# A change to a kernel

A Trainium2 kernel in Tile for eight cores. Each change is traced through the code before it is run; then its result is given, and at the end why.

## The inputs

From the reference program:

~~~python
kernel_name = 'mk_sandwich_d1_jaxref_r4_fad10a'
~~~

The reference program's inputs, by name, type and shape, before any split over the cores:

~~~text
L0_attn_x: bfloat16 [4, 1024, 256]
L0_attn_Wc_down: bfloat16 [256, 128]
L0_attn_Wq_up: bfloat16 [128, 256]
L0_attn_Wkv_up: bfloat16 [128, 32]
L0_attn_Wc_proj: bfloat16 [256, 256]
L0_ffn_centroids: bfloat16 [8, 256]
L0_ffn_ln_g: bfloat16 [8, 256]
L0_ffn_ln_b: bfloat16 [8, 256]
L0_ffn_W1: bfloat16 [8, 256, 1024]
L0_ffn_b1: bfloat16 [8, 1024]
L0_ffn_W2: bfloat16 [8, 1024, 256]
L0_ffn_b2: bfloat16 [8, 256]
~~~

## The kernel

This version passes the check below.

~~~python
import contextlib
import numpy as np
from concourse import mybir
import concourse.bass as bass
from concourse.libnrt import ArmIdentity
from concourse.kernels.custom_comms.operand import get_peer_info
dt = mybir.dt
AF = mybir.ActivationFunctionType
ALU = mybir.AluOpType
ET = mybir.EngineType
AX = mybir.AxisListType
F32, F16, BF = dt.float32, dt.float16, dt.bfloat16
EPS = 1e-5
GROUPS = [[0, 1], [2, 3]]
CAP = 64
NOV = 3
RANGE2 = 256.0
HIGH = 100000
def input_shard_spec():
    return {"L0_attn_x": (("core_a", "core_b"), None, None)}
def _tables():
    p = np.arange(128)
    ident = np.eye(128)
    upper = (p[:, None] < p[None, :]).astype(np.float64)
    ones = np.ones((128, 128))
    iota = np.tile(np.arange(896)[None], (128, 1))
    blocks = np.zeros((128, 512))
    for e in range(8):
        blocks[e, 64 * e:64 * e + 64] = 1
    cols = np.stack([p + 128 * s for s in range(5)] + [0 * p, 640 + (p % 64), 0 * p, 0 * p, 0 * p], 1)
    const_d = np.tile((512 - 64 - 64 * np.arange(8))[None], (128, 1))
    t16 = np.concatenate([ident, upper, ones, iota, blocks, cols, const_d, p[:, None]], 1).astype(np.float16)
    offs = {}
    o = 0
    for n, w in (("ident", 128), ("upper", 128), ("ones", 128), ("iota", 896), ("blocks", 512), ("cols", 10), ("const_d", 8), ("pcol", 1)):
        offs[n] = (o, w)
        o += w
    tok = np.array([2 * (i % 64) + i // 64 for i in range(128)])
    mask = np.stack([(tok[:, None] <= 2 * np.arange(64)[None] + a) for a in range(2)]).astype(np.float16) * np.float16(65504)
    tok2 = np.concatenate([tok, tok + 128])
    mask2 = np.stack([np.where(tok2[None] <= 2 * p[:, None] + a, 0.0, -1e30) for a in range(2)]).astype(np.float32)
    return t16, offs, mask, mask2
def kernel(tc, ins, outs):
    nc = tc.nc
    out = outs[0]
    x = ins["L0_attn_x"]
    t16, offs, mask_np, mask2_np = _tables()
    d_t16 = nc.inline_tensor(t16, name="k_t16")
    d_mask = nc.inline_tensor(mask_np, name="k_mask")
    d_mask2 = nc.inline_tensor(mask2_np, name="k_mask2")
    with contextlib.ExitStack() as es:
        cst = es.enter_context(tc.tile_pool(name="cst", bufs=1))
        wk = es.enter_context(tc.tile_pool(name="wk", bufs=2))
        pp = es.enter_context(tc.tile_pool(name="pp", bufs=13))
        ps_s = es.enter_context(tc.tile_pool(name="ps_s", bufs=2, space=bass.MemoryType.PSUM))
        ps_v = es.enter_context(tc.tile_pool(name="ps_v", bufs=1, space=bass.MemoryType.PSUM))
        ps_w = es.enter_context(tc.tile_pool(name="ps_w", bufs=2, space=bass.MemoryType.PSUM))
        pro_es = contextlib.ExitStack()
        pro = pro_es.enter_context(tc.tile_pool(name="pro", bufs=1))
        def psum_v(dtype=F32):
            return ps_v.tile([128, 1024 if dtype == F32 else 2048], dtype, name="v", tag="v")
        PVs = [None, None]
        def psum_s():
            return ps_s.tile([128, 2, 512], F32, name="s", tag="s")
        def psum_w(dtype=F32):
            return ps_w.tile([128, 512 if dtype == F32 else 1024], dtype, name="w", tag="w")
        xt = pro.tile([128, 4, 2, 256], BF, name="xt")
        def load_x(j, eng):
            eng.dma_start(out=xt[:, j], in_=x[0, 256 * j:256 * j + 256, :].rearrange("(p s) d -> p s d", s=2))
        T16 = cst.tile([128, t16.shape[1]], F16, name="T16")
        wc = cst.tile([128, 2, 128], BF, name="wc")
        wq = cst.tile([128, 256], BF, name="wq")
        wkv = cst.tile([128, 32], BF, name="wkv")
        load_x(0, nc.sync)
        load_x(1, nc.scalar)
        nc.scalar.dma_start(out=T16[:, 0:384], in_=d_t16[:, 0:384])
        nc.gpsimd.dma_start(out=wkv[:], in_=ins["L0_attn_Wkv_up"][:, :])
        nc.gpsimd.dma_start(out=wq[:], in_=ins["L0_attn_Wq_up"][:, :])
        nc.scalar.dma_start(out=wc[:], in_=ins["L0_attn_Wc_down"].rearrange("(k p) l -> p k l", p=128))
        nc.scalar.preload_act_table_set("natural_log_exp_and_others")
        load_x(2, nc.sync)
        load_x(3, nc.sync)
        pid = nc.partition_id([ET.PE, ET.SP])
        par = pid % 2
        mask = cst.tile([128, 64], F16, name="mask")
        xo = cst.tile([128, 4, 256], BF, name="xo")
        mask2 = pro.tile([128, 256], F32, name="mask2")
        wp = cst.tile([128, 2, 256], BF, name="wp")
        cen = cst.tile([8, 256], BF, name="cen")
        lng = cst.tile([128, 256], BF, name="lng")
        lnb = cst.tile([128, 256], BF, name="lnb")
        b2 = cst.tile([128, 256], BF, name="b2")
        b1 = cst.tile([128, 1024], BF, name="b1")
        W1 = cst.tile([128, 8, 2, 1024], BF, name="W1")
        W2 = cst.tile([128, 8, 8, 256], BF, name="W2")
        mhalf = cst.tile([128, 8], F32, name="mhalf")
        nc.gpsimd.memset(mhalf[:], -0.5)
        wqp = cst.tile([128, 16, 32], BF, name="wqp")
        wkp = cst.tile([128, 4, 32], BF, name="wkp")
        v_sb = cst.tile([128, 8, 32], F16, name="v_sb")
        def zero(t):
            nc.gpsimd.memset(t.bitcast(dt.uint32), 0)
        zero(wkp[:].rearrange("p r c -> p (r c)"))
        zero(wqp[:].rearrange("p r c -> p (r c)"))
        nc.gpsimd.tensor_copy(out=wkp[:, :, 0:16], in_=wkv[:, 0:16].unsqueeze(1).to_broadcast([128, 4, 16]))
        nc.gpsimd.tensor_copy(out=wqp[:, :, 0:16], in_=wq[:].rearrange("p (h d) -> p h d", h=16))
        zero(v_sb[:].rearrange("p r c -> p (r c)"))
        nc.gpsimd.memset(v_sb[:, :, 0:1], 1.0)
        for tile_ in (b2, lng, lnb, b1):
            zero(tile_[:])
        nc.sync.dma_start(out=mask[:], in_=d_mask[bass.ds(par, 1)].rearrange("o p c -> (o p) c"))
        nc.sync.dma_start(out=xo[:], in_=x[0].rearrange("(j p s) d -> s p j d", j=4, s=2)[bass.ds(par, 1)].rearrange("o p j d -> p (o j) d"))
        nc.sync.dma_start(out=wp[:], in_=ins["L0_attn_Wc_proj"].rearrange("(k p) n -> p k n", p=128))
        nc.sync.dma_start(out=cen[:], in_=ins["L0_ffn_centroids"][:, :])
        nc.sync.dma_start(out=T16[:, 384:], in_=d_t16[:, 384:])
        for dst, key in ((lng, "ln_g"), (lnb, "ln_b"), (b2, "b2"), (b1, "b1")):
            nc.sync.dma_start(out=dst[0:8], in_=ins["L0_ffn_" + key][:, :])
        for e in range(0, 8, 2):
            nc.sync.dma_start(out=W1[:, e:e + 2], in_=ins["L0_ffn_W1"][e:e + 2].rearrange("e (k p) f -> p e k f", p=128))
        for e in range(0, 8, 2):
            nc.sync.dma_start(out=W2[:, e:e + 2], in_=ins["L0_ffn_W2"][e:e + 2].rearrange("e (k p) d -> p e k d", p=128))
        nc.sync.dma_start(out=mask2[:], in_=d_mask2[bass.ds(par, 1)].rearrange("o p c -> (o p) c"))
        def tab(n, rows=128):
            o, w = offs[n]
            return T16[0:rows, o:o + w]
        ident, upper, ones = tab("ident"), tab("upper"), tab("ones")
        kbias = cst.tile([128, 1], F32, name="kbias")
        nc.vector.tensor_reduce(out=kbias[:], in_=ident.rearrange("p (r c) -> p r c", r=4)[:, :, 16:17].rearrange("p r c -> p (r c)"), axis=AX.X, op=ALU.add)
        sel32 = cst.tile([128, 1], F32, name="sel32")
        nc.vector.tensor_reduce(out=sel32[:], in_=ident.rearrange("p (r c) -> p r c", r=4)[:, :, 0:16], axis=AX.XY, op=ALU.add)
        sel = cst.tile([128, 1], BF, name="sel")
        nc.vector.tensor_copy(out=sel[:], in_=sel32[:])
        ident32 = cst.tile([128, 128], F32, name="ident32")
        nc.gpsimd.tensor_copy(out=ident32[:], in_=ident)
        identb = cst.tile([8, 8], BF, name="identb")
        nc.gpsimd.tensor_copy(out=identb[:], in_=T16[0:8, 0:8])
        xn = pro.tile([128, 4, 2, 256], F16, name="xn")
        xnT = pro.tile([128, 2, 4, 256], F16, name="xnT")
        latT = pro.tile([128, 4, 256], F16, name="latT")
        kT = cst.tile([128, 1024], F16, name="kT")
        qT = cst.tile([128, 4, 512], F16, name="qT")
        sqk = pro.tile([32, 1024], BF, name="sqk")
        sqq = pro.tile([128, 4, 512], BF, name="sqq")
        mv1 = cst.tile([128, 4, 2, 2], F32, name="mv1")
        rs1 = cst.tile([128, 4, 2], F32, name="rs1")
        latv = latT[:].rearrange("l j t -> l (j t)").rearrange("l (b c) -> l b c", c=128)
        def rsqrt(dst, src, on_act):
            if on_act:
                nc.scalar.activation(dst, src, AF.Ln)
                nc.scalar.activation(dst, dst, AF.Exp, scale=-0.5)
            else:
                n = src.shape[-1]
                nc.gpsimd.tensor_tensor(out=dst, in0=src, in1=mhalf[:, 0:n], op=ALU.pow)
        def copy(dst, src, on_act):
            if on_act:
                nc.scalar.copy(out=dst, in_=src)
            else:
                nc.vector.tensor_copy(out=dst, in_=src)
        def pro_stats(j, on_act):
            st = wk.tile([128, 2, 6], F32, name="st")
            for s in range(2):
                nc.vector.bn_stats(out=st[:, s], in_=xt[:, j, s])
            for s in range(2):
                nc.vector.bn_aggr(out=mv1[:, j, s], in_=st[:, s])
            nc.vector.tensor_scalar(rs1[:, j], mv1[:, j, :, 1], EPS, None, op0=ALU.add)
            rsqrt(rs1[:, j], rs1[:, j], on_act)
        def pro_norm(j):
            for s in range(2):
                nc.vector.tensor_scalar(xn[:, j, s], xt[:, j, s], mv1[:, j, s, 0:1], rs1[:, j, s:s + 1], op0=ALU.subtract, op1=ALU.mult)
        def pro_xT(j, act):
            pT = psum_w(F16)
            for k in range(2):
                for s in range(2):
                    nc.tensor.transpose(pT[:, (2 * k + s) * 128:(2 * k + s) * 128 + 128], xn[:, j, s, 128 * k:128 * k + 128], ident)
            for k in range(2):
                src = pT[:, 256 * k:256 * k + 256].rearrange("p (s h c) -> p h s c", s=2, h=2)
                dst = xnT[:, k, j].rearrange("p (h s c) -> p h s c", h=2, s=2)
                copy(dst, src, act and k == 0)
        def pro_lat(j, act):
            pl = psum_w()
            for k in range(2):
                nc.tensor.matmul(pl[:, 0:256], wc[:, k], xnT[:, k, j], start=(k == 0), stop=(k == 1))
            copy(latT[:, j], pl[:, 0:256], act)
        def pro_kv(j, act):
            pk = psum_w()
            nc.tensor.matmul(pk[:, 0:256], wkp[:].rearrange("p r c -> p (r c)"), latT[:, j], start=True, stop=True)
            for h in range(2):
                nc.tensor.matmul(pk[:, 256 + 16 * h:272 + 16 * h], latT[:, j, 128 * h:128 * h + 128], wkv[:, 16:32], start=True, stop=True)
            nc.vector.tensor_scalar(kT[:, 256 * j:256 * j + 256], pk[:, 0:256], kbias[:], None, op0=ALU.add)
            copy(v_sb[:, 2 * j:2 * j + 2, 1:17], pk[:, 256:288].rearrange("p (h c) -> p h c", h=2), act)
        def pro_q(jj, hg, act):
            pq = psum_w()
            for i in range(2):
                g = 2 * hg + i
                nc.tensor.matmul(pq[:, 256 * i:256 * i + 256], wqp[:, 4 * g:4 * g + 4].rearrange("p h c -> p (h c)"),
                                 latv[:, 4 * jj:4 * jj + 4, bass.ds(par * 64, 64)], start=True, stop=True)
            copy(qT[:, 2 * hg:2 * hg + 2, 256 * jj:256 * jj + 256], pq[:, 0:512].rearrange("p (g c) -> p g c", g=2), act)
        def squares_k():
            nc.vector.tensor_tensor(out=sqk[:], in0=kT[0:32], in1=kT[0:32], op=ALU.mult)
        def squares_q(jj):
            nc.vector.tensor_tensor(out=sqq[:, :, 256 * jj:256 * jj + 256], in0=qT[:, :, 256 * jj:256 * jj + 256], in1=qT[:, :, 256 * jj:256 * jj + 256], op=ALU.mult)
        def chunks(grp):
            q0, w = 128 * grp[0], 128 * len(grp)
            for kb in range(2 * grp[-1] + 2):
                c0 = max(q0, 64 * kb)
                n = q0 + w - c0
                gpc = 2 if n > 128 else 4
                for g0 in range(0, 4, gpc):
                    for rp in range(2):
                        yield kb, c0, n, gpc, g0, rp
        def score_exp(P, ch):
            kb, c0, n, gpc, g0, rp = ch
            sc = psum_s()
            for gi in range(gpc):
                for ri in range(2):
                    r = 2 * rp + ri
                    nc.tensor.matmul(sc[:, ri, gi * n:(gi + 1) * n], kT[32 * r:32 * r + 32, 128 * kb:128 * kb + 128],
                                     qT[32 * r:32 * r + 32, g0 + gi, c0:c0 + n], start=True, stop=True)
            nc.scalar.activation(P[:, :, 0:gpc * n], sc[:, :, 0:gpc * n], AF.Exp, scale=0.25)
        def newP():
            return pp.tile([128, 2, 512], F16, name="P", tag="P")
        def diag_mask(P, ch):
            kb, c0, n, gpc, g0, rp = ch
            if c0 == 64 * kb:
                pview = P[:, :, 0:gpc * n].rearrange("p r (g c) -> p r g c", g=gpc)
                nc.vector.tensor_tensor(out=pview[:, :, :, 0:64], in0=pview[:, :, :, 0:64],
                                        in1=mask[:].unsqueeze(1).unsqueeze(1).to_broadcast([128, 2, gpc, 64]), op=ALU.min)
        def add_values(pair, grp):
            q0 = 128 * grp[0]
            kb, c0, n, gpc, g0, _ = pair[0][1]
            gi_ = GROUPS.index(grp)
            if PVs[gi_] is None:
                PVs[gi_] = psum_v()[:].rearrange("p (g c) -> p g c", g=4)
            PV = PVs[gi_]
            for gi in range(gpc):
                g = g0 + gi
                for rp in range(2):
                    for ri in range(2):
                        r = 2 * rp + ri
                        nc.tensor.matmul(PV[32 * r:32 * r + 32, g, c0 - q0:c0 - q0 + n], v_sb[:, kb], pair[rp][0][:, ri, gi * n:(gi + 1) * n],
                                         start=(kb == 0 and g % 2 == 0), stop=(kb == 2 * grp[-1] + 1), skip_group_check=True)
        cT = cst.tile([128, 2, 8], BF, name="cT")
        gT = cst.tile([128, 2, 8], F32, name="gT")
        bT = cst.tile([128, 2, 8], F32, name="bT")
        def small_tables():
            pc = psum_w(BF)
            for k in range(2):
                for i, src in enumerate((cen, lng, lnb)):
                    nc.tensor.transpose(pc[:, 16 * i + 8 * k:16 * i + 8 * k + 8], src[0:8, 128 * k:128 * k + 128], identb[:])
            for i, dst in enumerate((cT, gT, bT)):
                nc.vector.tensor_copy(out=dst[:], in_=pc[:, 16 * i:16 * i + 16].rearrange("p (k e) -> p k e", k=2))
        def pairs(grp):
            chs = list(chunks(grp))
            return [(chs[i], chs[i + 1]) for i in range(0, len(chs), 2)]
        for j in range(2):
            pro_stats(j, True)
        pro_norm(0)
        pro_norm(1)
        pro_xT(0, True)
        pro_xT(1, True)
        pro_lat(0, True)
        pro_lat(1, True)
        pro_kv(0, True)
        pro_q(0, 0, True)
        pro_kv(1, True)
        pro_q(0, 1, True)
        side = []
        for j in (2, 3):
            pro_stats(j, False)
            side.append(lambda j=j: (pro_norm(j), pro_xT(j, False)))
        for j in (2, 3):
            side.append(lambda j=j: pro_lat(j, False))
        for j in (2, 3):
            side.append(lambda j=j: pro_kv(j, False))
        side.append(lambda: (pro_q(1, 0, False), squares_k()))
        side.append(lambda: (pro_q(1, 1, False), squares_q(0), squares_q(1)))
        side.append(small_tables)
        pend = []
        with tc.manual_schedule(engines={ET.PE}), tc.high_priority(offset=HIGH):
            for pair in pairs(GROUPS[0]):
                for ch in pair:
                    P = newP()
                    score_exp(P, ch)
                    pend.append((P, ch))
        for piece in side:
            piece()
        pn = psum_w()
        for j in range(4):
            for g in range(4):
                nc.tensor.matmul(pn[:, j:j + 1], sqq[:, g, 128 * j:128 * j + 128], sel[:], start=(g == 0), stop=(g == 3))
        for kb in range(8):
            nc.tensor.matmul(pn[:, 4 + kb:5 + kb], sqk[:, 128 * kb:128 * kb + 128], sel[0:32], start=True, stop=True)
        nm = wk.tile([128, 2], F32, name="nm")
        nc.vector.tensor_reduce(out=nm[:, 0:1], in_=pn[:, 0:4], axis=AX.X, op=ALU.max)
        nc.vector.tensor_reduce(out=nm[:, 1:2], in_=pn[:, 4:12], axis=AX.X, op=ALU.max)
        pnt = psum_w()
        for i in range(2):
            nc.tensor.transpose(pnt[0:1, 128 * i:128 * i + 128], nm[:, i:i + 1], ident32[:])
        nmr = wk.tile([1, 2], F32, name="nmr")
        nc.vector.tensor_reduce(out=nmr[:], in_=pnt[0:1, 0:256].rearrange("p (a b) -> p a b", a=2), axis=AX.X, op=ALU.max)
        safe = cst.tile([1, 1], dt.int32, name="safe")
        nc.vector.tensor_scalar(safe[:], nmr[:, 0:1], nmr[:, 1:2], RANGE2, op0=ALU.mult, op1=ALU.is_le)
        ok = nc.values_load(safe[0:1, 0:1], engines=[ET.PE, ET.Activation, ET.DVE, ET.Pool, ET.SP], min_val=0, max_val=1)
        with tc.If(ok == 0):
            for j in range(4):
                mrow = wk.tile([128, 4, 128], F16, name="mrow", bufs=1)
                nc.vector.memset(mrow[:], 0.0)
                nk = 256 * (j + 1)
                for h in range(16):
                    g, r = h // 4, h % 4
                    sf = psum_s()[:].rearrange("p a b -> p (a b)")
                    for o in range(0, nk, 512):
                        n = min(512, nk - o)
                        nc.tensor.matmul(sf[:, o:o + n], qT[32 * r:32 * r + 32, g, 128 * j:128 * j + 128], kT[32 * r:32 * r + 32, o:o + n], start=True, stop=True)
                    nc.vector.tensor_tensor(out=sf[:, nk - 256:nk], in0=sf[:, nk - 256:nk], in1=mask2[:], op=ALU.add)
                    nc.vector.tensor_reduce(out=mrow[:, g, 32 * r + 16:32 * r + 17], in_=sf[:, 0:nk], axis=AX.X, op=ALU.max, negate=True)
                pm = psum_w(F16)
                for g in range(4):
                    nc.tensor.transpose(pm[:, 128 * g:128 * g + 128], mrow[:, g], ident)
                nc.vector.tensor_tensor(out=qT[:, :, 128 * j:128 * j + 128], in0=pm[:, 0:512].rearrange("p (g c) -> p g c", g=4),
                                        in1=qT[:, :, 128 * j:128 * j + 128], op=ALU.add)
            for P, ch in pend:
                score_exp(P, ch)
        pro_es.close()
        late = es.enter_context(tc.tile_pool(name="late", bufs=1))
        by_logical = {}
        for k in range(128):
            a = ArmIdentity(k, n=128)
            by_logical[a.logical] = a
        W1x = late.tile([128, NOV, 2, 1024], BF, name="W1x")
        W2x = late.tile([128, NOV, 8, 256], BF, name="W2x")
        c32 = cst.tile([128, 10], F32, name="c32")
        tail = [False]
        flip = [0]
        wn = [0]
        spare = []
        def evac(dst, src, relu=False):
            flip[0] ^= 1
            if tail[0] and flip[0]:
                if relu:
                    nc.scalar.activation(dst, src, AF.Relu)
                else:
                    nc.scalar.copy(out=dst, in_=src)
            elif relu:
                nc.vector.tensor_scalar(dst, src, 0.0, None, op0=ALU.max)
            else:
                nc.vector.tensor_copy(out=dst, in_=src)
        def work():
            wn[0] += 1
            if tail[0] and wn[0] % 3:
                if not spare:
                    sc = psum_s()
                    spare.extend([sc[:, 0], sc[:, 1]])
                return spare.pop(0)
            return psum_w()
        nsl = 512 + CAP * NOV
        ne = CAP * NOV
        V = [{}, {}]
        def front(gi_, grp):
            nt = len(grp)
            PV = PVs[gi_]
            small = psum_v if tail[0] else psum_w
            G = f"g{gi_}"
            t_sb = cst.tile([128, nt, 256], F32, name="t_" + G)
            xln = cst.tile([128, nt, 256], F16, name="xln_" + G)
            xn4 = cst.tile([128, nt, 256], F16, name="xn4_" + G)
            OH = cst.tile([128, nt, 8], F16, name="OH_" + G)
            cc = cst.tile([128, nt], F32, name="cc_" + G)
            idx = cst.tile([128, nt], F32, name="idx_" + G)
            yu = wk.tile([128, 4, 256], F16, name="yu", bufs=1)
            for hb in range(2):
                if tail[0] and hb == 0:
                    nc.scalar.mul(out=yu[:, 0:2], in_=PV[:, 0:2], mul=1.0 / 256)
                else:
                    nc.vector.tensor_scalar(yu[:, 2 * hb:2 * hb + 2], PV[:, 2 * hb:2 * hb + 2], 1.0 / 256, None, op0=ALU.mult)
            yield
            pu = small(F16)
            for t in range(nt):
                for g in range(4):
                    nc.tensor.transpose(pu[:, 512 * t + 128 * g:512 * t + 128 * g + 128], yu[:, g, 128 * t:128 * t + 128], ident)
            puv = pu[:, 0:512 * nt].rearrange("p (t h c) -> p t h c", t=nt, c=32)
            rden = wk.tile([128, nt, 16], F32, name="rden", bufs=1)
            nc.vector.reciprocal(rden[:], puv[:, :, :, 0])
            y = wk.tile([128, nt, 16, 16], F16, name="y", bufs=1)
            nc.vector.tensor_tensor(out=y[:], in0=puv[:, :, :, 1:17], in1=rden[:].unsqueeze(3).to_broadcast([128, nt, 16, 16]), op=ALU.mult)
            yield
            yield
            py = small(F16)
            for t in range(nt):
                for k in range(2):
                    o = 128 * (2 * t + k)
                    nc.tensor.transpose(py[:, o:o + 128], y[:, t, 8 * k:8 * k + 8].rearrange("p h d -> p (h d)"), ident)
            yT = wk.tile([128, 2 * nt, 128], F16, name="yT", bufs=1)
            evac(yT[:], py[:, 0:256 * nt].rearrange("p (a c) -> p a c", c=128))
            yield
            pr = small()
            st2 = wk.tile([128, nt, 6], F32, name="st2")
            mv2 = wk.tile([128, nt, 2], F32, name="mv2")
            rs2 = wk.tile([128, nt], F32, name="rs2")
            for t in range(nt):
                for k in range(2):
                    nc.tensor.matmul(pr[:, 256 * t:256 * t + 256], yT[:, 2 * t + k], wp[:, k], start=(k == 0), stop=(k == 1))
            for t in range(nt):
                nc.vector.bn_stats(out=st2[:, t], in_=pr[:, 256 * t:256 * t + 256])
                nc.vector.bn_aggr(out=mv2[:, t], in_=st2[:, t])
            nc.vector.tensor_scalar(rs2[:], mv2[:, :, 1], EPS, None, op0=ALU.add)
            rsqrt(rs2[:], rs2[:], tail[0])
            yield
            yield
            st3 = wk.tile([128, nt, 6], F32, name="st3")
            mv3 = wk.tile([128, nt, 2], F32, name="mv3")
            ve3 = wk.tile([128, 2, nt], F32, name="ve3")
            rs3 = wk.tile([128, 2, nt], F32, name="rs3")
            for t, j in enumerate(grp):
                nc.vector.scalar_tensor_tensor(t_sb[:, t], pr[:, 256 * t:256 * t + 256], rs2[:, t:t + 1], xo[:, j], op0=ALU.mult, op1=ALU.add)
                nc.vector.bn_stats(out=st3[:, t], in_=t_sb[:, t])
                nc.vector.bn_aggr(out=mv3[:, t], in_=st3[:, t])
            nc.gpsimd.tensor_tensor(out=cc[:], in0=mv2[:, :, 0], in1=rs2[:], op=ALU.mult)
            nc.vector.tensor_scalar(ve3[:, 0], mv3[:, :, 1], EPS, None, op0=ALU.add)
            nc.vector.tensor_scalar(ve3[:, 1], mv3[:, :, 1], 1.0 + EPS, EPS * EPS, op0=ALU.mult, op1=ALU.add)
            rsqrt(rs3[:].rearrange("p a t -> p (a t)"), ve3[:].rearrange("p a t -> p (a t)"), tail[0])
            yield
            yield
            for t in range(nt):
                nc.vector.tensor_scalar(xln[:, t], t_sb[:, t], mv3[:, t, 0:1], rs3[:, 0, t:t + 1], op0=ALU.subtract, op1=ALU.mult)
            for t in range(nt):
                nc.gpsimd.tensor_scalar(xn4[:, t], t_sb[:, t], mv3[:, t, 0:1], rs3[:, 1, t:t + 1], op0=ALU.subtract, op1=ALU.mult)
            yield
            px = small(F16)
            for t in range(nt):
                for k in range(2):
                    o = 128 * (2 * t + k)
                    nc.tensor.transpose(px[:, o:o + 128], xln[:, t, 128 * k:128 * k + 128], ident)
            xT = wk.tile([128, 4, 128], F16, name="xT", bufs=1)
            evac(xT[:], px[:, 0:512].rearrange("p (a c) -> p a c", a=4))
            yield
            plg = small()
            for t in range(nt):
                for k in range(2):
                    nc.tensor.matmul(plg[:, 8 * t:8 * t + 8], xT[:, 2 * t + k], cT[:, k], start=(k == 0), stop=(k == 1))
            lg = wk.tile([128, nt, 8], F32, name="lg")
            nc.vector.tensor_copy(out=lg[:], in_=plg[:, 0:8 * nt].rearrange("p (t e) -> p t e", e=8))
            ix = wk.tile([128, nt, 8], dt.uint32, name="ix")
            mx = wk.tile([128, nt, 8], F32, name="mx")
            for t in range(nt):
                nc.vector.max(out=mx[:, t], in_=lg[:, t])
            for t in range(nt):
                nc.vector.max_index(out=ix[:, t], in_max=mx[:, t], in_values=lg[:, t])
            nc.vector.tensor_copy(out=idx[:], in_=ix[:, :, 0])
            for t in range(nt):
                nc.vector.tensor_scalar(OH[:, t], tab("iota")[:, 0:8], idx[:, t:t + 1], None, op0=ALU.is_equal)
            yield
            yield
            prk = small()
            for t in range(nt):
                for t2 in range(t):
                    nc.tensor.matmul(prk[:, 8 * t:8 * t + 8], ones, OH[:, t2], start=(t2 == 0), stop=False)
                nc.tensor.matmul(prk[:, 8 * t:8 * t + 8], upper, OH[:, t], start=(t == 0), stop=True)
            for t in range(nt):
                nc.tensor.matmul(prk[:, 8 * nt:8 * nt + 8], ones, OH[:, t], start=(t == 0), stop=(t == nt - 1))
            slot = cst.tile([128, nt], F32, name="slot_" + G)
            rk = wk.tile([128, 2, nt], F32, name="rk")
            tmp = wk.tile([128, nt, 8], F32, name="tmp")
            nc.vector.tensor_tensor(out=tmp[:], in0=OH[:], in1=prk[:, 0:8 * nt].rearrange("p (t e) -> p t e", e=8), op=ALU.mult)
            nc.vector.tensor_reduce(out=rk[:, 0], in_=tmp[:], axis=AX.X, op=ALU.add)
            cnt = wk.tile([128, 8], F32, name="cnt")
            nc.vector.tensor_copy(out=cnt[:], in_=prk[:, 8 * nt:8 * nt + 8])
            novf = wk.tile([128, 8], F32, name="novf")
            nc.vector.tensor_scalar(novf[:], cnt[:], float(CAP), None, op0=ALU.is_gt)
            for k in range(2, NOV + 1):
                nc.vector.scalar_tensor_tensor(novf[:], cnt[:], float(CAP * k), novf[:], op0=ALU.is_gt, op1=ALU.add)
            incl = wk.tile([128, 8], F32, name="incl")
            nc.vector.tensor_tensor_scan(incl[:], ones[:, 0:8], novf[:], 0.0, op0=ALU.mult, op1=ALU.add)
            exi = cst.tile([1, 8], dt.int32, name="exi_" + G)
            exc = wk.tile([128, NOV, 8], F32, name="exc")
            exf = cst.tile([128, NOV], F32, name="exf_" + G)
            nc.vector.tensor_tensor(out=exc[:], in0=incl[:].unsqueeze(1).to_broadcast([128, NOV, 8]),
                                    in1=tab("iota")[:, 0:NOV].unsqueeze(2).to_broadcast([128, NOV, 8]), op=ALU.is_le)
            nc.vector.tensor_reduce(out=exf[:], in_=exc[:], axis=AX.X, op=ALU.add)
            nc.vector.tensor_scalar(exf[:], exf[:], 7.0, None, op0=ALU.min)
            nc.vector.tensor_copy(out=exi[:, 0:NOV], in_=exf[0:1])
            for k in range(NOV):
                ex = nc.sync.value_load(exi[0:1, k:k + 1], min_val=0, max_val=7)
                nc.sync.dma_start(out=W1x[:, k], in_=ins["L0_ffn_W1"][bass.ds(ex, 1)].rearrange("o (k p) f -> p (o k) f", p=128))
                nc.sync.dma_start(out=W2x[:, k], in_=ins["L0_ffn_W2"][bass.ds(ex, 1)].rearrange("o (k p) d -> p (o k) d", p=128))
            V[gi_].update(locals())
            dd = wk.tile([128, 8], F32, name="dd")
            nc.vector.tensor_tensor(out=dd[:], in0=incl[:], in1=novf[:], op=ALU.subtract)
            nc.vector.scalar_tensor_tensor(dd[:], dd[:], float(CAP), tab("const_d"), op0=ALU.mult, op1=ALU.add)
            tmp2 = wk.tile([128, nt, 8], F32, name="tmp2")
            nc.vector.tensor_tensor(out=tmp2[:], in0=OH[:], in1=dd[:].unsqueeze(1).to_broadcast([128, nt, 8]), op=ALU.mult)
            nc.vector.tensor_reduce(out=rk[:, 1], in_=tmp2[:], axis=AX.X, op=ALU.add)
            nc.vector.scalar_tensor_tensor(slot[:], rk[:, 0], float(CAP), rk[:, 1], op0=ALU.is_ge, op1=ALU.mult)
            nc.vector.tensor_tensor(out=slot[:], in0=slot[:], in1=rk[:, 0], op=ALU.add)
            nc.vector.scalar_tensor_tensor(slot[:], idx[:], float(CAP), slot[:], op0=ALU.mult, op1=ALU.add)
            V[gi_].update(locals())
            yield
        def dispatch(gi_, grp):
            nt = len(grp)
            v = V[gi_]
            slot, exf, xn4 = v["slot"], v["exf"], v["xn4"]
            Pm = late.tile([128, nt, nsl], F16, name="Pm")
            for t in range(nt):
                nc.vector.tensor_scalar(Pm[:, t], tab("iota")[:, 0:nsl], slot[:, t:t + 1], None, op0=ALU.is_equal)
            oho = late.tile([128, NOV, CAP], F16, name="oho")
            nc.vector.tensor_tensor(out=oho[:], in0=exf[:].unsqueeze(2).to_broadcast([128, NOV, CAP]),
                                    in1=tab("pcol").unsqueeze(1).to_broadcast([128, NOV, CAP]), op=ALU.is_equal)
            ohf = oho[:].rearrange("p k c -> p (k c)")
            yield
            yield
            xs = late.tile([128, 2, nsl], F16, name="xs")
            for k in range(2):
                pd = work()
                for t in range(nt):
                    nc.tensor.matmul(pd[:, 0:512], xn4[:, t, 128 * k:128 * k + 128], Pm[:, t, 0:512], start=(t == 0), stop=(t == nt - 1))
                for e in range(8):
                    if tail[0] and k == 0:
                        nc.scalar.activation(xs[:, k, 64 * e:64 * e + 64], pd[:, 64 * e:64 * e + 64], AF.Identity, bias=bT[:, k, e:e + 1], scale=gT[:, k, e:e + 1])
                    else:
                        nc.vector.tensor_scalar(xs[:, k, 64 * e:64 * e + 64], pd[:, 64 * e:64 * e + 64], gT[:, k, e:e + 1], bT[:, k, e:e + 1], op0=ALU.mult, op1=ALU.add)
                yield
            ne = CAP * NOV
            pg = work()
            for k in range(2):
                nc.tensor.matmul(pg[:, ne * k:ne * k + ne], lng[:, 128 * k:128 * k + 128], ohf, start=True, stop=True)
            gx = wk.tile([128, 2 * ne], F32, name="gx", bufs=1)
            evac(gx[:], pg[:, 0:2 * ne])
            pd = work()
            for k in range(2):
                for t in range(nt):
                    nc.tensor.matmul(pd[:, ne * k:ne * k + ne], xn4[:, t, 128 * k:128 * k + 128], Pm[:, t, 512:nsl], start=(t == 0), stop=(t == nt - 1))
            xe = wk.tile([128, 2 * ne], F32, name="xe", bufs=1)
            nc.vector.tensor_tensor(out=xe[:], in0=pd[:, 0:2 * ne], in1=gx[:], op=ALU.mult)
            pb = work()
            for k in range(2):
                nc.tensor.matmul(pb[:, ne * k:ne * k + ne], lnb[:, 128 * k:128 * k + 128], ohf, start=True, stop=True)
            nc.vector.tensor_tensor(out=xs[:, :, 512:nsl], in0=pb[:, 0:2 * ne].rearrange("p (k c) -> p k c", k=2), in1=xe[:].rearrange("p (k c) -> p k c", k=2), op=ALU.add)
            yield
            V[gi_].update(locals())
        def begin(gi_):
            V[gi_]["hT"] = late.tile([128, 8, nsl], F16, name="hT")
            V[gi_]["ysb"] = late.tile([128, 6, 256], F16, name="ysb", bufs=2)
        def fixed(gi_, grp):
            v = V[gi_]
            xs, hT, ysb = v["xs"], v["hT"], v["ysb"]
            for f in range(8):
                ph = work()
                nc.tensor.matmul(ph[:, 0:512], b1[:, 128 * f:128 * f + 128], tab("blocks"), start=True, stop=False, skip_group_check=True)
                for e in range(8):
                    for k in range(2):
                        nc.tensor.matmul(ph[:, 64 * e:64 * e + 64], W1[:, e, k, 128 * f:128 * f + 128], xs[:, k, 64 * e:64 * e + 64],
                                         start=False, stop=(k == 1), skip_group_check=True)
                    if e == 3:
                        yield
                evac(hT[:, f, 0:512], ph[:, 0:512], relu=True)
                yield
            for ep in range(4):
                py2 = work()
                nc.tensor.matmul(py2[:, 0:256], tab("blocks")[:, 128 * ep:128 * ep + 128], b2[:], start=True, stop=False, skip_group_check=True)
                for f in range(8):
                    for i in range(2):
                        e = 2 * ep + i
                        nc.tensor.matmul(py2[64 * i:64 * i + 64, 0:256], hT[:, f, 64 * e:64 * e + 64], W2[:, e, f], start=False, stop=(f == 7), skip_group_check=True)
                    if f == 3:
                        yield
                evac(ysb[:, ep], py2[:, 0:256])
                yield
        def extra(gi_, grp):
            v = V[gi_]
            xs, hT, ysb, ohf = v["xs"], v["hT"], v["ysb"], v["ohf"]
            for f0 in range(0, 8, 2):
                ph = work()
                for f in range(f0, f0 + 2):
                    o = ne * (f - f0)
                    nc.tensor.matmul(ph[:, o:o + ne], b1[:, 128 * f:128 * f + 128], ohf, start=(f == f0), stop=False, skip_group_check=True)
                    for b in range(NOV):
                        for k in range(2):
                            nc.tensor.matmul(ph[:, o + 64 * b:o + 64 * b + 64], W1x[:, b, k, 128 * f:128 * f + 128], xs[:, k, 512 + 64 * b:576 + 64 * b],
                                             start=False, stop=(k == 1), skip_group_check=True)
                evac(hT[:, f0:f0 + 2, 512:nsl], ph[:, 0:2 * ne].rearrange("p (f c) -> p f c", f=2), relu=True)
                yield
            for b0 in range(0, NOV, 2):
                nb = min(2, NOV - b0)
                py2 = work()
                nc.tensor.matmul(py2[0:64 * nb, 0:256], ohf[:, 64 * b0:64 * (b0 + nb)], b2[:], start=True, stop=False, skip_group_check=True)
                for f in range(8):
                    for i in range(nb):
                        o = 512 + 64 * (b0 + i)
                        nc.tensor.matmul(py2[64 * i:64 * i + 64, 0:256], hT[:, f, o:o + 64], W2x[:, b0 + i, f], start=False, stop=(f == 7), skip_group_check=True)
                evac(ysb[0:64 * nb, 4 + b0 // 2], py2[0:64 * nb, 0:256])
            yield
        def unsort(gi_, grp):
            nt = len(grp)
            v = V[gi_]
            slot = v["slot"]
            psl = work()
            for t in range(nt):
                dg = wk.tile([128, 128], F16, name="dg")
                nc.vector.tensor_scalar(dg[:], ident, slot[:, t:t + 1], None, op0=ALU.mult)
                nc.tensor.matmul(psl[:, 128 * t:128 * t + 128], ones, dg[:], start=True, stop=True)
            srow = late.tile([128, 128 * nt], F16, name="srow", bufs=2)
            evac(srow[:], psl[:, 0:128 * nt])
            PT = late.tile([128, 6, 128 * nt], F16, name="PT", bufs=2)
            for s in range(4):
                nc.vector.tensor_scalar(PT[:, s], srow[:], c32[:, s:s + 1], None, op0=ALU.is_equal)
            nc.vector.tensor_scalar(PT[:, 4], srow[:], c32[:, 4:5], None, op0=ALU.is_equal)
            nc.vector.tensor_scalar(PT[0:64, 5], srow[0:64], c32[0:64, 6:7], None, op0=ALU.is_equal)
            yield
            V[gi_].update(locals())
        def finish(gi_, grp):
            nt = len(grp)
            G = f"g{gi_}"
            v = V[gi_]
            PT, ysb, xln, cc, t_sb = v["PT"], v["ysb"], v["xln"], v["cc"], v["t_sb"]
            og = cst.tile([128, nt, 256], BF, name="og_" + G)
            pm = work()
            mv4 = wk.tile([128, nt, 2], F32, name="mv4")
            rs4 = wk.tile([128, nt], F32, name="rs4")
            c4 = wk.tile([128, nt], F32, name="c4")
            for t in range(nt):
                dst = pm[:, 256 * t:256 * t + 256]
                nc.tensor.matmul(dst, ident, xln[:, t], start=True, stop=False)
                for s in range(5):
                    nc.tensor.matmul(dst, PT[:, s, 128 * t:128 * t + 128], ysb[:, s], start=False, stop=False)
                nc.tensor.matmul(dst, PT[0:64, 5, 128 * t:128 * t + 128], ysb[0:64, 5], start=False, stop=True)
            st4 = wk.tile([128, nt, 6], F32, name="st4")
            for t in range(nt):
                nc.vector.bn_stats(out=st4[:, t], in_=pm[:, 256 * t:256 * t + 256])
                nc.vector.bn_aggr(out=mv4[:, t], in_=st4[:, t])
            nc.vector.tensor_scalar(rs4[:], mv4[:, :, 1], EPS, None, op0=ALU.add)
            rsqrt(rs4[:], rs4[:], tail[0])
            yield
            yield
            nc.vector.tensor_tensor(out=c4[:], in0=mv4[:, :, 0], in1=rs4[:], op=ALU.mult)
            nc.vector.tensor_tensor(out=c4[:], in0=c4[:], in1=cc[:], op=ALU.add)
            w4 = wk.tile([128, nt, 256], F32, name="w4", bufs=1)
            for t in range(nt):
                nc.vector.tensor_scalar(w4[:, t], pm[:, 256 * t:256 * t + 256], rs4[:, t:t + 1], c4[:, t:t + 1], op0=ALU.mult, op1=ALU.subtract)
                nc.vector.tensor_tensor(out=og[:, t], in0=w4[:, t], in1=t_sb[:, t], op=ALU.add)
            yield
            every = evs[gi_]
            with tc.collective(replica_groups=[list(range(8))], shared_outs=[every[:]], sems=1, alternate_barrier_sems=True) as col:
                (recv,) = col.sems
                for arm in tc.SwitchCoreId([ET.Pool], n=128):
                    r = arm.logical % 8
                    root = by_logical[arm.logical - r]
                    if r != 0:
                        pi = get_peer_info(arm.pa, root.pa)
                        col.remote_dma(every[:, r].rearrange("p t d -> p (t d)"), og[:].rearrange("p t d -> p (t d)"), remote_sem=recv, pid=pi.peer_pid, routing_id=pi.peer_routing_id, dma_engine_mask=pi.peer_dma_mask)
                    else:
                        col.wait_entry_barrier(synchronizes=[every[:]])
                        tot = sum(bin(get_peer_info(by_logical[arm.logical + k].pa, root.pa).peer_dma_mask).count("1") for k in range(1, 8))
                        col.wait_inc(recv, tot, acquire=[every[:]])
            ov = out.rearrange("b (j p s) d -> p b s j d", j=4, s=2)
            oeng = nc.scalar if gi_ else nc.sync
            for t, j in enumerate(grp):
                oeng.dma_start(out=ov[:, 0, 0, j], in_=og[:, t])
            for r in range(1, 8):
                (oeng if r % 2 else nc.sync).dma_start(out=ov[:, r // 2, r % 2, grp[0]:grp[-1] + 1], in_=every[:, r])
        evs = []
        for i, grp in enumerate(GROUPS):
            if i == 0:
                every = late.tile([128, 8, len(grp), 256], BF, name="every")
                zero(every[:].rearrange("p r t d -> p (r t d)"))
            evs.append(every)
        nc.vector.tensor_copy(out=c32[:], in_=tab("cols"))
        A, B = GROUPS
        fA = front(0, A)
        with tc.manual_schedule(engines={ET.PE}), tc.high_priority(offset=HIGH):
            for P, ch in pend:
                diag_mask(P, ch)
            doneA = [(pend[i], pend[i + 1]) for i in range(0, len(pend), 2)]
            doneB = []
            for pair in pairs(B):
                cur = []
                for ch in pair:
                    P = newP()
                    score_exp(P, ch)
                    diag_mask(P, ch)
                    cur.append((P, ch))
                    if doneA:
                        add_values(doneA.pop(0), A)
                        if not doneA:
                            next(fA)
                if not doneA and doneB:
                    add_values(doneB.pop(0), B)
                doneB.append(tuple(cur))
            while doneB:
                add_values(doneB.pop(0), B)
        def run(*gens):
            for g in gens:
                for _ in g:
                    pass
        run(fA, dispatch(0, A))
        tail[0] = True
        begin(0)
        run(extra(0, A), fixed(0, A))
        with tc.high_priority(offset=HIGH):
            run(front(1, B))
        begin(1)
        with tc.high_priority(offset=HIGH // 2):
            run(dispatch(1, B))
        with tc.high_priority(offset=HIGH // 4):
            run(unsort(0, A), finish(0, A))
        run(fixed(1, B), extra(1, B), unsort(1, B), finish(1, B))
~~~

## The check

Each version is built for the chip and then run in the instruction-level simulator with its race detector on. The run must end, and the outputs must be finite and agree with the reference within bounds. A version can fail by a data race, a semaphore race, a deadlock, NaN or inf, wrong values, a read of memory that it has not written, or a refusal by the build. The simulator fills memory that was never written with NaN and refuses most reads of bytes that still belong to an earlier tile. Tile gives a tile its slot at its first write; tiles of one tag take their slots in the order in which the code first writes them, while other ready work may be reordered; a deadlock over slots is found when the kernel is built.

## Change 1, to the kernel above

~~~diff
--- before.py
+++ after.py
@@ -16,6 +16,7 @@
 NOV = 3
 RANGE2 = 256.0
 HIGH = 100000
+AHEAD = 2
 def input_shard_spec():
     return {"L0_attn_x": (("core_a", "core_b"), None, None)}
 def _tables():
@@ -124,16 +125,6 @@
             o, w = offs[n]
             return T16[0:rows, o:o + w]
         ident, upper, ones = tab("ident"), tab("upper"), tab("ones")
-        kbias = cst.tile([128, 1], F32, name="kbias")
-        nc.vector.tensor_reduce(out=kbias[:], in_=ident.rearrange("p (r c) -> p r c", r=4)[:, :, 16:17].rearrange("p r c -> p (r c)"), axis=AX.X, op=ALU.add)
-        sel32 = cst.tile([128, 1], F32, name="sel32")
-        nc.vector.tensor_reduce(out=sel32[:], in_=ident.rearrange("p (r c) -> p r c", r=4)[:, :, 0:16], axis=AX.XY, op=ALU.add)
-        sel = cst.tile([128, 1], BF, name="sel")
-        nc.vector.tensor_copy(out=sel[:], in_=sel32[:])
-        ident32 = cst.tile([128, 128], F32, name="ident32")
-        nc.gpsimd.tensor_copy(out=ident32[:], in_=ident)
-        identb = cst.tile([8, 8], BF, name="identb")
-        nc.gpsimd.tensor_copy(out=identb[:], in_=T16[0:8, 0:8])
         xn = pro.tile([128, 4, 2, 256], F16, name="xn")
         xnT = pro.tile([128, 2, 4, 256], F16, name="xnT")
         latT = pro.tile([128, 4, 256], F16, name="latT")
@@ -256,6 +247,16 @@
             pro_stats(j, True)
         pro_norm(0)
         pro_norm(1)
+        kbias = cst.tile([128, 1], F32, name="kbias")
+        nc.vector.tensor_reduce(out=kbias[:], in_=ident.rearrange("p (r c) -> p r c", r=4)[:, :, 16:17].rearrange("p r c -> p (r c)"), axis=AX.X, op=ALU.add)
+        sel32 = cst.tile([128, 1], F32, name="sel32")
+        nc.vector.tensor_reduce(out=sel32[:], in_=ident.rearrange("p (r c) -> p r c", r=4)[:, :, 0:16], axis=AX.XY, op=ALU.add)
+        sel = cst.tile([128, 1], BF, name="sel")
+        nc.vector.tensor_copy(out=sel[:], in_=sel32[:])
+        ident32 = cst.tile([128, 128], F32, name="ident32")
+        nc.gpsimd.tensor_copy(out=ident32[:], in_=ident)
+        identb = cst.tile([8, 8], BF, name="identb")
+        nc.gpsimd.tensor_copy(out=identb[:], in_=T16[0:8, 0:8])
         pro_xT(0, True)
         pro_xT(1, True)
         pro_lat(0, True)
@@ -275,15 +276,33 @@
         side.append(lambda: (pro_q(1, 0, False), squares_k()))
         side.append(lambda: (pro_q(1, 1, False), squares_q(0), squares_q(1)))
         side.append(small_tables)
-        pend = []
+        A, B = GROUPS
+        pairsA, pairsB = pairs(A), pairs(B)
+        def scored(pair):
+            res = []
+            for ch in pair:
+                P = newP()
+                score_exp(P, ch)
+                diag_mask(P, ch)
+                res.append((P, ch))
+            return tuple(res)
+        def attend(todo, grp):
+            prev = None
+            for pair in todo:
+                cur = scored(pair)
+                if prev:
+                    add_values(prev, grp)
+                prev = cur
+            return prev
         with tc.manual_schedule(engines={ET.PE}), tc.high_priority(offset=HIGH):
-            for pair in pairs(GROUPS[0]):
-                for ch in pair:
-                    P = newP()
-                    score_exp(P, ch)
-                    pend.append((P, ch))
+            last = attend(pairsA, A)
         for piece in side:
             piece()
+        ahead = []
+        with tc.manual_schedule(engines={ET.PE}), tc.high_priority(offset=HIGH):
+            add_values(last, A)
+            for pair in pairsB[:AHEAD]:
+                ahead.append(scored(pair))
         pn = psum_w()
         for j in range(4):
             for g in range(4):
@@ -319,8 +338,11 @@
                     nc.tensor.transpose(pm[:, 128 * g:128 * g + 128], mrow[:, g], ident)
                 nc.vector.tensor_tensor(out=qT[:, :, 128 * j:128 * j + 128], in0=pm[:, 0:512].rearrange("p (g c) -> p g c", g=4),
                                         in1=qT[:, :, 128 * j:128 * j + 128], op=ALU.add)
-            for P, ch in pend:
-                score_exp(P, ch)
+            add_values(attend(pairsA, A), A)
+            for pair in ahead:
+                for P, ch in pair:
+                    score_exp(P, ch)
+                    diag_mask(P, ch)
         pro_es.close()
         late = es.enter_context(tc.tile_pool(name="late", bufs=1))
         by_logical = {}
@@ -513,11 +535,9 @@
                 pd = work()
                 for t in range(nt):
                     nc.tensor.matmul(pd[:, 0:512], xn4[:, t, 128 * k:128 * k + 128], Pm[:, t, 0:512], start=(t == 0), stop=(t == nt - 1))
-                for e in range(8):
-                    if tail[0] and k == 0:
-                        nc.scalar.activation(xs[:, k, 64 * e:64 * e + 64], pd[:, 64 * e:64 * e + 64], AF.Identity, bias=bT[:, k, e:e + 1], scale=gT[:, k, e:e + 1])
-                    else:
-                        nc.vector.tensor_scalar(xs[:, k, 64 * e:64 * e + 64], pd[:, 64 * e:64 * e + 64], gT[:, k, e:e + 1], bT[:, k, e:e + 1], op0=ALU.mult, op1=ALU.add)
+                nc.vector.tensor_tensor(out=xs[:, k, 0:512].rearrange("p (e c) -> p e c", e=8), in0=pd[:, 0:512].rearrange("p (e c) -> p e c", e=8),
+                                        in1=gT[:, k].unsqueeze(2).to_broadcast([128, 8, 64]), op=ALU.mult)
+                nc.vector.tensor_tensor(out=xs[:, k, 0:512], in0=xs[:, k, 0:512], in1=bx[:, k], op=ALU.add)
                 yield
             ne = CAP * NOV
             pg = work()
@@ -664,29 +684,16 @@
                 zero(every[:].rearrange("p r t d -> p (r t d)"))
             evs.append(every)
         nc.vector.tensor_copy(out=c32[:], in_=tab("cols"))
-        A, B = GROUPS
+        bx = late.tile([128, 2, 512], F16, name="bx")
+        nc.gpsimd.tensor_copy(out=bx[:].rearrange("p k (e c) -> p k e c", e=8), in_=bT[:].unsqueeze(3).to_broadcast([128, 2, 8, 64]))
         fA = front(0, A)
+        next(fA)
         with tc.manual_schedule(engines={ET.PE}), tc.high_priority(offset=HIGH):
-            for P, ch in pend:
-                diag_mask(P, ch)
-            doneA = [(pend[i], pend[i + 1]) for i in range(0, len(pend), 2)]
-            doneB = []
-            for pair in pairs(B):
-                cur = []
-                for ch in pair:
-                    P = newP()
-                    score_exp(P, ch)
-                    diag_mask(P, ch)
-                    cur.append((P, ch))
-                    if doneA:
-                        add_values(doneA.pop(0), A)
-                        if not doneA:
-                            next(fA)
-                if not doneA and doneB:
-                    add_values(doneB.pop(0), B)
-                doneB.append(tuple(cur))
-            while doneB:
-                add_values(doneB.pop(0), B)
+            for pair in pairsB[AHEAD:]:
+                ahead.append(scored(pair))
+                add_values(ahead.pop(0), B)
+            while ahead:
+                add_values(ahead.pop(0), B)
         def run(*gens):
             for g in gens:
                 for _ in g:
~~~

### Trace

1. The hunks in order.
   - A constant `AHEAD = 2` is added.
   - `kbias`, `sel32`, `sel`, `ident32` and `identb` move from before the prologue to after `pro_norm(1)`. All are in `cst`.
   - The group-A phase now masks and accumulates at once through `scored` and `attend`. It touches `pp` tag "P" (13 slots), `ps_s` tag "s" and `ps_v` tag "v". After the side pieces, `add_values(last, A)` and two B pairs follow, kept in `ahead`.
   - The `If` redoes A into `PVs[0]` with new P tiles, and rewrites the P tiles in `ahead`.
   - In `dispatch`, eight scale-and-bias instructions per k become two `tensor_tensor` over `xs[:, k, 0:512]`, with `gT` and a new `bx`.
   - `bx` (`late`, F16 [128,2,512]) is added, `next(fA)` moves forward, and the B loop is rewritten.

2. Moved constants. Readers are `pro_kv` (`kbias[:]`), `small_tables` (`identb[:]`), `pn` (`sel[:]`) and `pnt` (`ident32[:]`). The earliest call is `pro_kv(0, True)`, after the new place. The functions resolve the names when called, so every read follows its writer.

3. Chunks by hand. A: q0=0, w=256, kb 0..3. kb=0 has n=256, gpc=2, 4 chunks; kb=1 has c0=64, n=192, 4; kb=2 has n=128, gpc=4, 2; kb=3 has n=64, 2. That is 12 chunks, 6 pairs. B: q0=256, kb 0..7. kb 0..4 have n=256, 4 each; kb=5 has n=192, 4; kb=6 and 7 have 2 each. That is 28 chunks, 14 pairs. The two chunks of a pair share kb and g0 and have rp 0 and 1, as `kb, c0, n, gpc, g0, _ = pair[0][1]` needs.

4. Is every A pair accumulated once and in order? `attend` scores pair 0 and adds nothing; it scores pair 1 and adds pair 0; it scores pair 5, adds pair 4 and returns pair 5. `add_values(last, A)` then adds pair 5 (kb=3). For B, `ahead` starts with pairs 0 and 1 (kb=0). The loop appends pair 2 and pops 0, up to appending 13 and popping 11; the `while` pops 12 and 13. All 14 are added once.

5. Written bits in PV. The PV view has four g of 256 fp32, so g 0 and 1 fill one bank and g 2 and 3 the next. At kb=0, g=0 has `start`, which clears its quadrant's bits over the bank; g=1 follows without `start` and overwrites. g=2 and g=3 repeat this in the second bank. The Trainium skill's page on PSUM gives this clearing by bank and quadrant. n=256 at kb=0 covers all columns, and `v_sb` has 32 columns, so every partition of each quadrant is written. The PE sequence is fixed by `manual_schedule` in these blocks.

6. Do the P slots run out? A uses at most two pairs (4 tiles) at once by need. The two B pairs keep 4 tiles across the `If`, which leaves 9 of 13. Inside the `If`, at most 4 of the 12 A tiles are live at once by need, each freed by an `add_values` inside it. Question: would strict rotation make the tenth new tile wait for one in `ahead`? Slots come from a free pool, so a held tile takes only its own slot. In the last loop at most three pairs (6 tiles) are live. No cycle of slots appears.

7. PE order across blocks. The second manual block scores B columns 256 to 511 of `qT`, written by `pro_q(1, 0, ...)` and `pro_q(1, 1, ...)` in `side`, traced before it. The keys at kb=0 come from `pro_kv(0)`. Side pieces use `psum_w` and never wait for `ps_s`, `ps_v` or P tiles of the second block. Dependencies run one way.

8. The `ps_v` slot. `PVs[0]` holds the only slot until its last reader, the two `yu` instructions. `next(fA)` runs them up to the first `yield`, before the B loop is traced. They contain no PE work, so VectorE can run them after the `If`, whatever their priority. `PVs[1]` gets its slot after that. `front(0)` reads `PVs[0]`, set long before. The remaining yields are consumed by `run(fA, ...)`, as before.

9. The `If`, if taken. `qT` is written after the earlier score reads; A is rescored into fresh tiles and PV restarted at kb=0 with `start`, so the old sums are overwritten. `score_exp(P, ch)` and `diag_mask(P, ch)` rewrite the four tiles of `ahead` from the shifted `qT`. Pairs 2 to 13 are scored after the `If`. Nothing stale survives. No `manual_schedule` covers PE there, so could g=1 overtake g=0's `start`? Both wait for the same P tiles and are traced in the right order at one level of priority. The path matters only when the norm product exceeds 256. If it is not taken, PV and P are already complete.

10. Could inf reach PV before the `If`? With the product of squared norms at most 256, |q·k| is at most 16, and exp(0.25·16) is about 55, well within F16. Beyond that, PV could hold inf, but the taken branch restarts it. Whether the simulator would object to an intermediate inf is not settled by the lines; the branch is the fallback for unusually large scores.

11. New `dispatch` operands. `in0=pd[:, 0:512]` is PSUM F32, `gT[:, k]` broadcast is SBUF F32 [128,8,64], and the output is SBUF F16. The Trainium skill's page on PSUM allows a VectorE instruction one PSUM tensor input, and there is one. The second op is in place on identical bytes, element for element; `tensor_tensor` has no 2-port mode, so no half runs ahead. Tile orders the two. An extra F16 rounding of about 5e-4 relative is added, a rounding of the size already made when `xs` is stored.

12. `bx`. The writer is `nc.gpsimd.tensor_copy` from `bT`, in SBUF, so GpSimd is legal. [128,2,8,64] with a step-0 last dim on the source gives `bx[k, 64e+c] = bT[k, e]`, which matches the old per-e bias. `bT` is written in `small_tables`, run in `side`. `bx` is bound before `run(fA, dispatch(0, A))`, so the closure finds it; it is read again for B with no rewrite.

13. Space. With 32-byte padding, `cst` is about 97,152 bytes, `pp` 13·2048 = 26,624, `wk` about 14,208, `late` about 65,408 including `bx` at 2,048. The sum is about 203,400 against about 208 KiB, some 9 KiB free. PSUM: 2·2 + 2 + 2 = 8 banks, unchanged.

14. PE and ScalarE neighbours. Score matmuls of different row tiles still write separate banks (`sc[:, ri]`), and the value matmuls use all 128 rows with separate column quadrants. Mixing them brings no two row tiles into one bank. `mask` is now read earlier, but its DMA is traced before, and Tile adds the wait.

15. Weighing. No step ended in a fault. The riskiest new access is the P tiles and PV accumulator held across the `If`. They close with `add_values(attend(pairsA, A), A)`, which starts PV afresh, and with the rewriting loop over `ahead`; 4 held tiles of 13 leave room. A small doubt remains over slot handling for P tiles created within the `If`. The forecast is a pass.

Verdict before the run: it passes the check (chance of passing: 80 in 100).

### Result

The version passed the check.

## Why change 1 passed

A near version read memory that it had not written, or went out of bounds:

~~~text
concourse.bass_interp.WorkerFailure: Worker process crashed during simulation: 1 (exit code 1), 2 (exit code 1), 3 (exit code 1), 4 (exit code 1), 5 (exit code 1), 6 (exit code 1), 7 (exit code 1), 8 (exit code 1)
Worker 1 raised RuntimeError: Attempt to read data for sbuf tensor qT_181 (id: 30) accessed memory that's uninitialized
(The other workers' errors are in this exception's `raised`, and on stderr.)
~~~

From that version to this one:

~~~diff
--- before.py
+++ after.py
@@ -295,14 +295,13 @@
                 prev = cur
             return prev
+        with tc.manual_schedule(engines={ET.PE}), tc.high_priority(offset=HIGH):
+            last = attend(pairsA, A)
+        for piece in side:
+            piece()
         ahead = []
         with tc.manual_schedule(engines={ET.PE}), tc.high_priority(offset=HIGH):
-            last = attend(pairsA, A)
+            add_values(last, A)
             for pair in pairsB[:AHEAD]:
                 ahead.append(scored(pair))
-                if last:
-                    add_values(last, A)
-                    last = None
-        for piece in side:
-            piece()
         pn = psum_w()
         for j in range(4):
~~~

The version could most easily have broken where B pairs are scored ahead of the `If`. `for pair in pairsB[:AHEAD]: ahead.append(scored(pair))` reads `qT` columns 256 to 511, since B has q0 = 256 and kb = 0 gives n = 256. Before the `If`, which may add to them, those columns are written only by `pro_q(1, 0, False)` and `pro_q(1, 1, False)`, which sit in `side`. `pro_q(0, ...)` fills only columns 0 to 255.

The line that keeps it right is `for piece in side: piece()`, which here stands before the block that scores B. Tile derives a dependency from what has been traced, so a read traced before its first writer has nothing to wait for; this rule comes from the language's tracing of accesses and is borne out by the message.

In the near version the same `scored(pair)` calls stood inside the first PE block and the `side` loop followed them. Its run stopped with `sbuf tensor qT_181` "accessed memory that's uninitialized". The message names no columns, but 256 to 511 are the only columns of `qT` that this version reads before their writers are traced. Group A reads columns 0 to 255 and keys up to 511; for these, `kT` blocks 2 and 3 come from `pro_kv(1, True)`, traced in the prologue, so A may be scored before `side`.

On a chip. No chip run of this version is shown, and a pass in the simulator leaves that open.

The trace in hindsight. The forecast was right. Step 7 decided it: it names the B columns 256 to 511, their writers in `side`, and the trace order; the near run confirms that point.

Step 9 is true where it says "Both wait for the same P tiles": for kb = 0 with gpc = 2, g = 0 and 1 share one pair, so that holds for the first bank, and g = 2 and 3 share the next pair, so the same holds for the second.

Step 10 left an intermediate inf open; the pass does not show whether the branch was taken. The pass settles step 6's and the last step's doubt over slots, since a slot deadlock is found at build. Step 6's free pool and step 9's order inside the `If` rested on the scheduler's behaviour, not on printed lines.

To carry over. When work is scored ahead of its old place, list the columns it reads and check that the calls writing exactly those columns are traced earlier; deferred pieces in a list count only where the loop runs them.
